# Mamba state-space scan and top-two expert feed-forward with layer norms

A Trainium2 kernel in raw Bass, and a series of changes to it. Each change is traced through the code, then its result is given.

The kernel normalises 8192 tokens in eight turns, picks two experts per token and scatters the rows, sorted by expert, into `sorted_x`. A main loop over 16 chunks of 8 state pairs then runs two pipelines side by side: the state-space scan (Pool multiplies in `inflow_of`, the vector engine scans and gates, TensorE projects and ScalarE applies the activations) and one expert tile per turn, which SP loads, TensorE, ScalarE and the vector engine compute, and Pool adds into `expert_d` with `scatter_y`. Expert results lag by two turns, use two `y_out` buffers, and take their row offsets from an eight-slot ring in `meta`. A final phase combines input, Mamba output and expert output into `out`. All order between engines comes from explicit semaphores, several of which start with a seeded count.

## The inputs

The reference program's inputs, by name, type and shape:

~~~text
L0_attn_x: float32 [8, 1024, 256]
L0_attn_W_in: float32 [256, 512]
L0_attn_b_in: float32 [512]
L0_attn_conv_w: float32 [256, 1, 4]
L0_attn_conv_b: float32 [256]
L0_attn_W_bc: float32 [256, 32]
L0_attn_b_bc: float32 [32]
L0_attn_W_dt: float32 [256, 256]
L0_attn_b_dt: float32 [256]
L0_attn_A_log: float32 [256, 16]
L0_attn_D: float32 [256]
L0_attn_W_out: float32 [256, 256]
L0_attn_b_out: float32 [256]
L0_attn_ln_g: float32 [256]
L0_attn_ln_b: float32 [256]
L0_ffn_gate_w: float32 [256, 8]
L0_ffn_w1: float32 [8, 256, 512]
L0_ffn_b1: float32 [8, 512]
L0_ffn_ln1_g: float32 [8, 512]
L0_ffn_ln1_b: float32 [8, 512]
L0_ffn_w2: float32 [8, 512, 256]
L0_ffn_b2: float32 [8, 256]
L0_ffn_ln_g: float32 [256]
L0_ffn_ln_b: float32 [256]
~~~

## The kernel

This version passes the check below. Parts that the changes do not touch are left out, as marked.

~~~python
import numpy as np
import concourse.bass as bass
from concourse import mybir
from contextlib import ExitStack, contextmanager
ALU = mybir.AluOpType
ACT = mybir.ActivationFunctionType
AX = mybir.AxisListType
F32 = mybir.dt.float32
BF16 = mybir.dt.bfloat16
I32 = mybir.dt.int32
BATCH, SEQ, DIM, STATE, TAPS = 8, 1024, 256, 16, 4
EXPERTS, HIDDEN = 8, 512
P = 128
EPS = 1e-5
KD = DIM // P
KH = HIDDEN // P
TOKENS = BATCH * SEQ
ROW = DIM + 16
TOK = EXPERTS
RING = 8
TILES = TOKENS // P
CHUNK = 512
TPC = CHUNK // P
CHUNKS = TOKENS // CHUNK
PAIRS = STATE // 2
SORTED = 2 * TILES + EXPERTS
LAG = 2
AHEAD = 2
REGION = TILES + 1
FFN_TURNS = SORTED
MAMBA_TURNS = CHUNKS * PAIRS
LOADED = FFN_TURNS + 2
IDLE_BLOCKS = LOADED - 2 * TILES
BLOCKS = EXPERTS * REGION + IDLE_BLOCKS
GROUP = 8
TURNS = TILES // GROUP
PARTS = 3
BC = 2 * STATE
TASKS = [None, "gate0", None, "dt0", "dt1", None, "gate1", None]
BC_TURN = 2
CONV_TURN = 2
GATE_TURN = 6
DT_TAKEN = TASKS.index("dt1") + 1
END_BUFS = 4
CONSTS = 22 + 5
class Chain:
    def __init__(self, eng, sem):
        self.eng, self.sem, self.base, self.n = eng, sem, 0, 0
    def mark(self, ins):
        ins.then_inc(self.sem, 1)
        self.n += 1
    def wait(self):
        self.eng.wait_ge(self.sem, self.base + self.n)
    @contextmanager
    def turn(self, i, turns, per_turn):
        base, n = self.base, self.n
        self.base, self.n = base + n + i * per_turn, 0
        yield
        assert self.n == per_turn, (self.n, per_turn)
        self.base, self.n = base, n + turns * per_turn
def build_program(nc, x, W_in, b_in, conv_w, conv_b, W_bc, b_bc, W_dt, b_dt, A_log, D_skip, W_out, b_out,
# ... lines 62 to 64 left out
    xnT_d = nc.dram_tensor("xnT_d", [CHUNKS + 2, P, KD * CHUNK], F32).ap()
    ssm_d = nc.dram_tensor("ssm_d", [CHUNKS + 2, P, KD * CHUNK], F32).ap()
    sorted_x = nc.dram_tensor("sorted_x", [BLOCKS * P, ROW], F32).ap()
    expert_d = nc.dram_tensor("expert_d", [TOKENS + P, DIM], F32).ap()
    mamba_d = nc.dram_tensor("mamba_d", [TOKENS + CHUNK, DIM], F32).ap()
    B_rows_d = nc.dram_tensor("B_rows_d", [CHUNKS + 1, STATE, CHUNK], F32).ap()
    b1_parts_d = nc.dram_tensor("b1_parts_d", [PARTS, EXPERTS * HIDDEN], BF16).ap()
    b2_parts_d = nc.dram_tensor("b2_parts_d", [PARTS, EXPERTS * DIM], BF16).ap()
    ctx = ExitStack()
    with ctx:
        def sb(name, shape, dt=F32):
            return ctx.enter_context(nc.sbuf_tensor(name, shape, dt))
        def pb(name, shape):
            return ctx.enter_context(nc.psum_tensor(name, shape, F32))
        def sem(name):
            return ctx.enter_context(nc.semaphore(name))
# ... lines 81 to 114 left out
            def __init__(self, tensor, size):
                self.tensor, self.size, self.at = tensor, size, 0
            def take(self, *shape):
                n = int(np.prod(shape))
                v = self.tensor[:, self.at:self.at + n]
                self.at += n
                assert self.at <= self.size, (self.at, self.size)
                if len(shape) == 2:
                    return v.rearrange("p (a b) -> p a b", a=shape[0])
                if len(shape) == 3:
                    return v.rearrange("p (a b c) -> p a b c", a=shape[0], b=shape[1])
                return v
# ... lines 127 to 136 left out
        FIRST = -(-scan_area.at // ROW)
        FIRST_TURNS = -(-FIRST // GROUP)
        gate_silu.append(scan_area.take(KD, CHUNK))
        dt_sb.append(scan_area.take(KD, CHUNK))
        JOIN = KD * CHUNK + 1
# ... lines 142 to 179 left out
        h_last = sb("h_last", [P, KD, STATE])
        xin = sb("xin", [P, ROW])
        meta = sb("meta", [P, RING, ROW - DIM])
        meta_tok = meta[:, :, :].bitcast(I32)[:, :, TOK:TOK + 1]
        ffn_xT = sb("ffn_xT", [P, KD, P])
        h_norm = sb("h_norm", [P, HIDDEN])
        h_T = sb("h_T", [P, 2, KH, P])
        y_out = sb("y_out", [P, 2, DIM])
        stats = sb("stats", [P, GROUP, 6])
        turn_mv = sb("turn_mv", [P, GROUP, 2])
        hstats = sb("hstats", [P, 6])
        hmv = sb("hmv", [P, 2])
        hln = sb("hln", [P, 1])
        held = sb("held", [P, 1])
        hrs = sb("hrs", [P, 1])
        tiles_of, tiles_end, skipped = (sb(f"te{i}", [P, EXPERTS]) for i in range(3))
        psY = pb("psY", [P, KD * CHUNK])
        psC = pb("psC", [P, 2 * CHUNK])
        psB = pb("psB", [P, CHUNK])
        psH = pb("psH", [P, HIDDEN])
        psT = pb("psT", [P, HIDDEN])
        psX = pb("psX", [P, HIDDEN])
        psTr = [psH, psT]
        ssm_bank = [psC[:, 0:CHUNK], psC[:, CHUNK:], psB[:, :], psC[:, 0:CHUNK]]
        names = """gate_zero join_zero w_small w_in w_mamba w_ffn w_end biases_in pads_found pad_fill b_split b_split_out b_rows_in consts_pool zeros_ready
            zero_fill x_in ve_ready sqrt_ready xn_ready tr_ready T_copied logits_done xT_store0 xT_store1
            scores_ready exp_ready chosen_ready counts_ready logits_taken placed xn_kept tables_ready pad_ready xn_stored scattered_first scattered dve_chain A_exp diag_ready
            xT_loaded ssm_ready ssm_taken ssm_store0 ssm_store1 gate_ready xpad_free xpad_loaded gate_raw gate_done conv_ready xc_ready bc_ready
            bc_taken bc_rest_ready bc_mid_ready dt_ready bcp_ready soft_taken soft_exp soft_ready dtx_ready seed_done B_stored B_loaded0 B_loaded1 repC_ready
            exp_done dbx_done scan_done hC_done sum_done y_taken yT_ready y_gated out_ready mo_copied mo_stored
            xin_loaded xin_T xT_copied h_ready bn_done var_ready hln_ready rstd_ready norm_done hT_done gelu_done
            y_ready y_copied y_stored pool_consts
            e_bias e_xb e_chain e_var e_ln e_root e_scale e_norm e_gain e_sum""".split()
        names += [f"{n}{q}" for n in ("ex_in", "e_done", "e_store") for q in range(END_BUFS)]
        S = {n: sem(n) for n in names}
        block = ctx.enter_context(nc.Block())
        def column(v, k):
            return v.rearrange("(k p o) -> k p o", p=P, o=1)[k]
        def everywhere(v):
            return v.rearrange("(a n) -> a n", a=1).to_broadcast([P, v.shape[0]])
        small_loads = [
            (gate_sb[:, :, :], gate_w.rearrange("(k p) e -> p k e", p=P)),
            (A_sb[:, :, :], A_log.rearrange("(k p) n -> p k n", p=P)),
            (conv_w_sb[:, :, :], conv_w.rearrange("(k p) o t -> p k (o t)", p=P)),
            (b_out_rep[:, :], everywhere(b_out)),
        ]
        for dst, src, n in ((b_in_sb, b_in, 2 * KD), (conv_b_sb, conv_b, KD), (b_dt_sb, b_dt, KD), (D_sb, D_skip, KD)):
# ... lines 227 to 238 left out
        W_SMALL, W_MAMBA = 16 * len(small_loads), 16 * len(mamba_loads)
        W_FFN = 16 * (len(w1_loads) + len(w2_loads) + len(rep_loads))
        @block.sync
        def _(sp):
            for name in ["x_in", "mo_stored"] + [f"e_store{q}" for q in range(END_BUFS)]:
                sp.sem_inc(S[name], 16)
            for dst, src in ((bsplit[:, 0:32], b1), (bsplit[:, 32:48], b2)):
                sp.dma_start(dst, src.rearrange("e h -> (e h)").rearrange("(p c) -> p c", p=P)).then_inc(S["biases_in"], 16)
            def load_x(j):
                sp.wait_ge(S["x_in"], j * 16 + 16)
                sp.dma_start(xn_all[:, bass.ds(j * GROUP, GROUP), :],
                             x[bass.ds(j * (GROUP * P), GROUP * P), :].rearrange("(n p) d -> p n d", p=P)
                             ).then_inc(S["x_in"], 16)
            load_x(0)
            sp.dma_start(W_in_sb[:, :, :], W_in.rearrange("(k p) n -> p k n", p=P)).then_inc(S["w_in"], 16)
            with sp.Fori(1, TURNS) as j:
                load_x(j)
            for dst, src in mamba_loads:
# ... lines 257 to 270 left out
            sp.wait_ge(S["b_split"], 5)
            sp.dma_start(b1_parts_d.rearrange("r (p c) -> p r c", p=P), bsplit_bf[:, :, 0:32]).then_inc(S["b_split_out"], 16)
            sp.dma_start(b2_parts_d.rearrange("r (p c) -> p r c", p=P), bsplit_bf[:, :, 32:48]).then_inc(S["b_split_out"], 16)
            sp.wait_ge(S["b_split_out"], 32)
            sp.dma_start(b1_rows[:, :, :].rearrange("r e h -> r (e h)"), b1_parts_d).then_inc(S["b_rows_in"], 16)
            sp.dma_start(b2_rows[:, :, :].rearrange("r e h -> r (e h)"), b2_parts_d).then_inc(S["b_rows_in"], 16)
            for dst, src in w1_loads[w1_after:] + w2_loads[w2_after:]:
                sp.dma_start(dst, src).then_inc(S["w_ffn"], 16)
            def load_ssm(g):
                sp.wait_ge(S["xpad_free"], g + 1)
                sp.dma_start(xpad[:, :, TAPS - 1:], ssm_d[bass.ds(g, 1)].rearrange("o p (k t) -> p (o k) t", k=KD)
                             ).then_inc(S["xpad_loaded"], 16)
            sp.wait_ge(S["ssm_store0"], 16 + 16)
            load_ssm(0)
            sp.wait_ge(S["scattered_first"], 16 * 2 * FIRST)
            sp.wait_ge(S["xn_stored"], 16 * FIRST_TURNS)
            sp.wait_ge(S["xT_store0"], 16 + 16)
            sp.dma_start(xT_in, xnT_d[0].rearrange("p (k t) -> p k t", k=KD)).then_inc(S["xT_loaded"], 16)
            sp.wait_ge(S["pads_found"], 1)
            for e in range(EXPERTS):
                row = sp.value_load(pad_row[0:1, e:e + 1], min_val=0, max_val=EXPERTS * REGION * P - P)
                sp.dma_start(sorted_x[bass.ds(row, P), :], xin[:, :]).then_inc(S["pad_fill"], 16)
            sp.wait_ge(S["tables_ready"], 1)
            sp.wait_ge(S["xT_store0"], 16 * TURNS + 16)
            sp.wait_ge(S["xT_store1"], 16 * TURNS + 16)
            sp.wait_ge(S["ssm_store0"], 16 * TURNS + 16)
            sp.wait_ge(S["ssm_store1"], 16 * TURNS + 16)
            for dst, src in w1_loads[:w1_after] + w2_loads[:w2_after]:
                sp.dma_start(dst, src).then_inc(S["w_ffn"], 16)
            def load_tile(t, slot):
                row = sp.value_load(row_of[0:1, bass.ds(t, 1)], min_val=0, max_val=BLOCKS * P - P)
                if not (isinstance(t, int) and t == 0):
                    sp.wait_ge(S["xin_T"], t)
                sp.dma_start(xin[:, 0:DIM], sorted_x[bass.ds(row, P), 0:DIM]).then_inc(S["xin_loaded"], 16)
                sp.dma_start(meta[:, slot, :], sorted_x[bass.ds(row, P), DIM:]).then_inc(S["xin_loaded"], 16)
            def load_chunk(g):
                sp.dma_start(xT_in, xnT_d[bass.ds(g, 1)].rearrange("o p (k t) -> p (o k) t", k=KD)).then_inc(S["xT_loaded"], 16)
            def store_B(g):
                sp.wait_ge(S["bc_taken"], g + 1)
                sp.dma_start(B_rows_d[bass.ds(g, 1)].rearrange("o n t -> (o n) t"), bc_f[0:STATE, :]).then_inc(S["B_stored"], 16)
            def load_B(p, g, pr):
                if pr == 0:
                    sp.wait_ge(S["B_stored"], 16 * (g + 1))
                if not isinstance(p, int):
                    sp.wait_ge(S["dbx_done"], 2 * p)
                sp.dma_start(B_rep[pr % 2], B_rows_d[bass.ds(g, 1), 2 * pr:2 * pr + 2, :].to_broadcast([P, 2, CHUNK])
                             ).then_inc(S[f"B_loaded{pr % 2}"], 16)
            def store_mamba(c):
                sp.wait_ge(S["mo_copied"], c + 1)
                sp.dma_start(mamba_d[bass.ds(c * CHUNK, CHUNK), :].rearrange("(q p) d -> p q d", p=P),
                             mo_stage[:, :].rearrange("p (q d) -> p q d", d=DIM)).then_inc(S["mo_stored"], 16)
# ... lines 322 to 351 left out
            sp.wait_ge(S["xin_loaded"], 32 * LOADED)
            sp.wait_ge(S["y_stored"], 16 * (FFN_TURNS + LAG + 2))
            sp.wait_ge(S["xT_loaded"], 16 * (CHUNKS + 2))
            sp.wait_ge(S["xpad_loaded"], 16 * (CHUNKS + 2))
# ... lines 356 to 369 left out
            def store_pair(k, q):
                t0 = (k * END_BUFS + q) * (2 * P)
                sp.wait_ge(S[f"e_done{q}"], k + 1 + 1)
                sp.dma_start(out[bass.ds(t0, 2 * P), :].rearrange("(n p) d -> p n d", p=P), eo[q]).then_inc(S[f"e_store{q}"], 16)
# ... lines 374 to 384 left out
        def _(pool):
            pool.memset(y_out[:, :, :], 0.0).then_inc(S["zeros_ready"], 1)
            pool.memset(xin[:, :], 0.0).then_inc(S["pool_consts"], 1)
            pool.memset(meta[:, :, :], 0.0).then_inc(S["pool_consts"], 1)
            pool.memset(row_all[:, :, DIM + TOK:], 0.0).then_inc(S["pool_consts"], 1)
            pool.wait_ge(S["pool_consts"], 3)
            pool.iota(xin[:, DIM + TOK:DIM + TOK + 1].bitcast(I32), pattern=[[0, 1]], base=TOKENS, channel_multiplier=1
                      ).then_inc(S["pad_ready"], 1)
            pool.iota(meta_tok[:, :, 0], pattern=[[0, RING]], base=TOKENS, channel_multiplier=1).then_inc(S["pool_consts"], 1)
            pool.iota(row_tok, pattern=[[P, TILES]], base=0, channel_multiplier=1).then_inc(S["pool_consts"], 1)
            for k in range(2):
                pool.memset([ident, before][k][:, :], 0.0 if k == 0 else 1.0).then_inc(S["pool_consts"], 1)
            pool.memset(pick[:, :, :], 0.0).then_inc(S["pool_consts"], 1)
            pool.wait_ge(S["pool_consts"], 5 + 3)
            pool.affine_select(out=ident[:, :], in_=ident[:, :], compare_op=ALU.not_equal, fill=1.0, base=0,
                               pattern=[[-1, P]], channel_multiplier=1).then_inc(S["pool_consts"], 1)
            pool.affine_select(out=before[:, :], in_=before[:, :], compare_op=ALU.is_gt, fill=0.0, base=0,
                               pattern=[[1, P]], channel_multiplier=-1).then_inc(S["pool_consts"], 1)
            for r in range(PARTS):
                pool.wait_ge(S["pool_consts"], 5 + 5 + r)
                pool.affine_select(out=pick[:, :, :], in_=pick[:, :, :], compare_op=ALU.not_equal, fill=1.0,
                                   base=-(BC * r + STATE), pattern=[[-1, STATE], [0, P]], channel_multiplier=1
                                   ).then_inc(S["pool_consts"], 1)
            pool.memset(ones[:, :], 1.0).then_inc(S["pool_consts"], 1)
            pool.memset(ones_bf[:, :], 1.0).then_inc(S["pool_consts"], 1)
            pool.memset(eps_col[:, :], EPS).then_inc(S["pool_consts"], 1)
            pool.memset(half_neg[:, :], -0.5).then_inc(S["pool_consts"], 1)
            pool.memset(h_T[:, :, :, :], 0.0).then_inc(S["pool_consts"], 1)
            pool.memset(ones_e, 1.0).then_inc(S["pool_consts"], 1)
            pool.memset(not_first, 1.0).then_inc(S["pool_consts"], 1)
            pool.memset(expert_of[:, 0:AHEAD], 0).then_inc(S["pool_consts"], 1)
            for v, step in ((iota_e[:, :], 1), (iota_tile[:, :], P), (slots, 1), (row_next, REGION * P), (row_base, REGION * P)):
                pool.iota(v, pattern=[[step, v.shape[1]]], base=0, channel_multiplier=0,
                          allow_small_or_imprecise_dtypes=True).then_inc(S["pool_consts"], 1)
            pool.wait_ge(S["pool_consts"], CONSTS - 1)
            pool.memset(not_first[:, :, 0:1], 0.0).then_inc(S["pool_consts"], 1)
            for i in range(TILES):
                if i % GROUP == 0:
                    pool.wait_ge(S["xn_kept"], i // GROUP + 1 + 1)
                    pool.wait_ge(S["placed"], i // GROUP + 1)
                for k in range(2):
                    pool.indirect_dma_start(
                        out=sorted_x, out_offset=bass.IndirectOffsetOnAxis(ap=place[:, i, k:k + 1], axis=0),
                        in_=row_all[:, i, :], in_offset=None).then_inc(S["scattered_first" if i < FIRST else "scattered"], 16)
            pool.sem_inc(S["dbx_done"], 2)
            def scatter_y(slot, buf):
                pool.indirect_dma_start(out=expert_d, out_offset=bass.IndirectOffsetOnAxis(ap=meta_tok[:, slot, :], axis=0),
                                        in_=y_out[:, buf, :], in_offset=None, compute_op=ALU.add).then_inc(S["y_stored"], 16)
            def y_at_hand(u):
                pool.wait_ge(S["y_copied"], u + 1 + 1)
                pool.wait_ge(S["y_stored"], 16 * (u + 2))
            pool.wait_ge(S["zero_fill"], 16 * 6)
            scatter_y((-2 - LAG) % RING, 0)
            pool.wait_ge(S["scattered"], 16 * 2 * (TILES - FIRST))
            pool.wait_ge(S["xn_stored"], 16 * TURNS)
            pool.memset(gate_silu[1], 0.0).then_inc(S["gate_zero"], 1)
            pool.memset(h_sb[:, 2:4], 0.0).then_inc(S["gate_zero"], 1)
            for v in (decay_row, inflow_row):
                pool.memset(v[:, :, CHUNK:CHUNK + 1], 0.0).then_inc(S["join_zero"], 1)
            def inflow_of(s, n, k, g, chunk):
                par = n // 2 % 2
                pool.wait_ge(S[f"B_loaded{par}"], 16 * (chunk * (PAIRS // 2) + n // 4 + 1))
                pool.wait_ge(S["scan_done"], s + 2 - k)
                if n == 0:
                    pool.wait_ge(S["dtx_ready"], g + 1)
                pool.tensor_tensor(inflow[:, k], dtx, B_rep[par][:, k].rearrange("p (a t) -> p a t", a=1).to_broadcast([P, KD, CHUNK]),
                                   ALU.mult).then_inc(S["dbx_done"], 1)
            for k in range(2):
                inflow_of(k, k, k, 0, 0)
            with pool.Fori(0, BATCH) as b:
                for half in range(2):
                    for pr in range(PAIRS):
                        c = b * 2 + half
                        s = c * STATE + pr * 2
                        chunk = c + (pr + 1) // PAIRS
                        y_at_hand(c * PAIRS + pr - 1)
                        inflow_of(s + 2, (pr * 2 + 2) % STATE, 0, c + 1, chunk)
                        inflow_of(s + 3, (pr * 2 + 3) % STATE, 1, c + 1, chunk)
                        scatter_y((pr - 1 - LAG) % RING, (pr - 1) % 2)
            for u in range(MAMBA_TURNS - 1, FFN_TURNS + LAG):
                y_at_hand(u)
                scatter_y((u - LAG) % RING, u % 2)
            pool.wait_ge(S["y_stored"], 16 * (FFN_TURNS + LAG + 2))
            pool.wait_ge(S["mo_stored"], 16 * (CHUNKS + 1) + 16)
            pool.wait_ge(S["xT_loaded"], 16 * (CHUNKS + 2))
            pool.wait_ge(S["exp_done"], CHUNKS * STATE + 2)
            pool.wait_ge(S["dbx_done"], CHUNKS * STATE + 2 + 2)
            pool.wait_ge(S["w_end"], 16 * len(end_loads))
            pool.tensor_tensor(e_b0, e_b0, e_b1, ALU.add).then_inc(S["e_bias"], 1)
            pool.wait_ge(S["e_bias"], 1)
            for u in range(TILES // 2):
                q, k = u % END_BUFS, u // END_BUFS
                pool.wait_ge(S[f"ex_in{q}"], 48 * (k + 1))
                if k > 0:
                    pool.wait_ge(S["e_sum"], u - END_BUFS + 1)
# ... lines 480 to 482 left out
        def _(act):
            for name in ("xT_store0", "xT_store1", "ssm_store0", "ssm_store1"):
                act.sem_inc(S[name], 16)
            for dst, src in small_loads:
                act.dma_start(dst, src).then_inc(S["w_small"], 16)
            act.wait_ge(S["pool_consts"], CONSTS)
            def root_of(j):
                act.wait_ge(S["ve_ready"], j + 1)
                nc.scalar.activation(rstd[:, bass.ds(j * GROUP, GROUP)], mean_var[:, bass.ds(j * GROUP, GROUP), 1],
                                     ACT.Sqrt, bias=eps_col[:, 0:1]).then_inc(S["sqrt_ready"], 1)
            def exp_of(j):
                act.wait_ge(S["scores_ready"], j + 1)
                nc.scalar.activation(probs, scratch, ACT.Exp).then_inc(S["exp_ready"], 1)
# ... lines 496 to 507 left out
            def keep(j):
# ... lines 509 to 512 left out
                if not isinstance(j, int):
                    act.wait_ge(S["xn_stored"], 16 * j)
                act.dma_start(expert_d[bass.ds(j * (GROUP * P), GROUP * P), :].rearrange("(n p) d -> p n d", p=P),
                              xn_all[:, bass.ds(j * GROUP, GROUP), :]).then_inc(S["xn_stored"], 16)
            def take_ssm(j):
                for i in range(2 * KD):
# ... lines 519 to 554 left out
            def copy_xT(t):
                act.wait_ge(S["xin_T"], t + 1)
                if isinstance(t, int) and t == 0:
                    act.wait_ge(S["y_ready"], 1)
                else:
                    act.wait_ge(S["y_ready"], t)
                    act.wait_ge(S["h_ready"], t)
                nc.scalar.activation(ffn_xT[:, :, :], psX[:, 0:KD * P].rearrange("p (k t) -> p k t", k=KD), ACT.Copy
                                     ).then_inc(S["xT_copied"], 1)
            def copy_y(u, slot, buf, e):
                act.wait_ge(S["y_ready"], u + 1)
                act.wait_ge(S["y_stored"], u * 16 + 16)
                nc.scalar.activation(y_out[:, buf, :], psX[:, DIM:2 * DIM], ACT.Copy, scale=meta[:, slot, bass.ds(e, 1)]
                                     ).then_inc(S["y_copied"], 1)
            def expert(t):
                return act.value_load(expert_of[0:1, bass.ds(t + AHEAD, 1)], min_val=0, max_val=EXPERTS - 1)
            def hidden_root(u):
                act.wait_ge(S["var_ready"], u + 1)
                nc.scalar.activation(hln[:, :], hmv[:, 1:2], ACT.Ln, bias=eps_col[:, 0:1]).then_inc(S["hln_ready"], 1)
                act.wait_ge(S["hln_ready"], u + 1)
                nc.scalar.activation(hrs[:, :], hln[:, :], ACT.Exp, scale=-0.5).then_inc(S["rstd_ready"], 1)
            def gelu(u, buf, e):
                act.wait_ge(S["hT_done"], u + 1 + 1)
                for k in range(KH):
                    a = nc.scalar.activation(h_T[:, buf, k, :], psT[:, k * P:(k + 1) * P], ACT.Gelu,
                                             scale=g1_T[:, bass.ds(e * KH + k, 1)], bias=be1_T[:, bass.ds(e * KH + k, 1)])
                a.then_inc(S["gelu_done"], 1)
            def with_exp():
                nc.scalar.preload_act_table_set("natural_log_exp_and_others")
            def with_gelu():
                nc.scalar.preload_act_table_set("gelu_and_others")
            def take(name, g, par):
                hd = int(name[-1]) if name[-1].isdigit() else 0
                if name[:4] == "gate":
                    act.wait_ge(S["gate_ready"], 2 * g + hd + 1)
                    nc.scalar.activation(gate_silu[par][:, hd], psB[:, :], ACT.Identity, bias=b_in_sb[:, KD + hd:KD + hd + 1]
                                         ).then_inc(S["gate_raw"], 1)
                elif name == "bc":
                    if not isinstance(g, int):
                        act.wait_ge(S["B_stored"], 16 * g)
                    act.wait_ge(S["bc_ready"], g + 1)
                    nc.scalar.activation(bc_f, psB[0:PARTS * BC, :], ACT.Identity, bias=b_bc_sb[:, 0:1])
                    nc.scalar.activation(bc_parts[par], psB[0:PARTS * BC, :], ACT.Identity, bias=b_bc_sb[:, 0:1]
                                         ).then_inc(S["bc_taken"], 1)
                elif name[:2] == "dt":
                    act.wait_ge(S["dt_ready"], 2 * g + hd + 1)
                    nc.scalar.activation(mid[:, hd], psB[:, :], ACT.Abs, bias=b_dt_sb[:, hd:hd + 1])
                    nc.scalar.activation(dt_sb[par][:, hd], psB[:, :], ACT.Relu, bias=b_dt_sb[:, hd:hd + 1]
                                         ).then_inc(S["soft_taken"], 1)
            def bc_middle(g, par):
                act.wait_ge(S["bc_rest_ready"], g + 1)
                nc.scalar.activation(bc_mid, bc_rest, ACT.Copy)
                nc.scalar.activation(bc_parts[par][BC:2 * BC, :], bc_rest[BC:2 * BC, :], ACT.Copy).then_inc(S["bc_mid_ready"], 1)
            def conv_silu(g):
                act.wait_ge(S["conv_ready"], g + 1)
                nc.scalar.activation(x_conv, mid, ACT.Silu).then_inc(S["xc_ready"], 1)
            def copy_sum(c):
                act.wait_ge(S["sum_done"], c * PAIRS + 2)
                act.wait_ge(S["mo_stored"], c * 16 + 16)
                nc.scalar.activation(y_sb[:, :, :], psY[:, :].rearrange("p (q d) -> p q d", q=TPC), ACT.Copy
                                     ).then_inc(S["y_taken"], 1)
            def gate_silu_of(g, par):
                act.wait_ge(S["gate_raw"], 2 * g + 2)
                nc.scalar.activation(gate_silu[par], gate_silu[par], ACT.Silu).then_inc(S["gate_done"], 1)
            def soft_exp(g):
                act.wait_ge(S["soft_taken"], 2 * g + 2)
                nc.scalar.activation(mid, mid, ACT.Exp, scale=-1.0).then_inc(S["soft_exp"], 1)
            def soft_ln(g):
                act.wait_ge(S["soft_exp"], g + 1)
                nc.scalar.activation(mid, mid, ACT.Ln, bias=1.0).then_inc(S["soft_ready"], 1)
            act.wait_ge(S["scattered_first"], 16 * 2 * FIRST)
            act.wait_ge(S["xn_stored"], 16 * FIRST_TURNS)
            for name in ("gate0", "gate1"):
                take(name, 0, 0)
            conv_silu(0)
            with_exp()
            take("bc", 0, 0)
            bc_middle(0, 0)
            take("dt0", 0, 0)
            take("dt1", 0, 0)
            soft_exp(0)
            soft_ln(0)
            act.wait_ge(S["gate_zero"], 2)
            act.sem_inc(S["gate_done"], 1)
            for k in range(2):
                decay_of(k, k, k, 0, 0)
            copy_xT(0)
            with act.Fori(0, BATCH) as b:
                for half in range(2):
                    for pr in range(PAIRS):
                        c = b * 2 + half
                        u = c * PAIRS + pr
                        s = c * STATE + pr * 2
                        g, ahead = c + 1, 1 - half
                        state = [(pr * 2 + 2 + k) % STATE for k in range(2)]
                        par = half if pr < PAIRS - 1 else ahead
                        e, e_y = expert(u), expert(u - LAG)
                        if pr == 0:
                            copy_sum(c)
# ... lines 654 to 656 left out
                        copy_xT(u + 1)
                        if pr > 0 and TASKS[pr - 1] is not None:
                            take(TASKS[pr - 1], g, ahead)
                        if pr == BC_TURN + 3:
# ... lines 661 to 664 left out
                        with_gelu()
                        copy_y(u, (pr - LAG) % RING, pr % 2, e_y)
                        gelu(u, pr % 2, e)
                        if pr == BC_TURN + 1:
# ... lines 669 to 686 left out
            def root(k, off):
                q = off % END_BUFS
                act.wait_ge(S["e_var"], k * END_BUFS + off + 1)
                nc.scalar.activation(enm[q], emv[q][:, :, :, 1], ACT.Ln, bias=eps_col[:, 0:1]).then_inc(S["e_ln"], 1)
                act.wait_ge(S["e_ln"], k * END_BUFS + off + 1)
                nc.scalar.activation(ers[q], enm[q], ACT.Exp, scale=-0.5).then_inc(S["e_root"], 1)
# ... lines 693 to 700 left out
            def copy_out(k, off):
                q, n = off % END_BUFS, k + off // END_BUFS
                act.wait_ge(S["e_sum"], k * END_BUFS + off + 1)
                act.wait_ge(S[f"e_store{q}"], 16 * n + 16)
                nc.scalar.activation(eo[q], psY[:, q % 2 * CHUNK:(q % 2 + 1) * CHUNK].rearrange("p (t d) -> p t d", t=2), ACT.Copy
                                     ).then_inc(S[f"e_done{q}"], 1)
            PAIRS_E = TILES // 2
# ... lines 708 to 722 left out
        def _(pe):
            for name, ahead in (("tr_ready", 1), ("sum_done", 2), ("hT_done", 1)):
                pe.sem_inc(S[name], ahead)
            pe.wait_ge(S["pool_consts"], CONSTS)
            pe.wait_ge(S["w_small"], W_SMALL)
            def logits_of(j, q):
# ... lines 729 to 736 left out
            RANKS_AFTER = GROUP - 3
# ... lines 738 to 766 left out
            def ranks(j):
                pe.wait_ge(S["chosen_ready"], j + 1)
                n = GROUP * EXPERTS
                nc.tensor.matmul(psY[:, 0:n], before[:, :], scratch.rearrange("p t e -> p (t e)"), start=True, stop=True)
                nc.tensor.matmul(psY[:, CHUNK:CHUNK + n], ones[:, :], scratch.rearrange("p t e -> p (t e)"), start=True, stop=True
                                 ).then_inc(S["counts_ready"], 1)
# ... lines 773 to 777 left out
            def transpose_x(t):
# ... lines 779 to 781 left out
                if not (isinstance(t, int) and t < 2):
                    pe.wait_ge(S["y_copied"], t - 1 + 1)
                for k in range(KD):
                    m = nc.tensor.transpose(psX[:, k * P:(k + 1) * P], xin[:, k * P:(k + 1) * P], ident[:, :])
                m.then_inc(S["xin_T"], 1)
            def transpose_h(u):
                pe.wait_ge(S["norm_done"], u + 1 + 1)
                pe.wait_ge(S["gelu_done"], u + 1)
                for k in range(KH):
                    m = nc.tensor.transpose(psT[:, k * P:(k + 1) * P], h_norm[:, k * P:(k + 1) * P], ident[:, :])
                m.then_inc(S["hT_done"], 1)
            def expert(t):
                return pe.value_load(expert_of[0:1, bass.ds(t + AHEAD, 1)], min_val=0, max_val=EXPERTS - 1)
# ... lines 795 to 802 left out
            def down(u, buf, e):
                pe.wait_ge(S["y_copied"], u + 1 + 1 + 1)
                pe.wait_ge(S["gelu_done"], u + 1 + 1)
                for k in range(KH):
                    nc.tensor.matmul(psX[:, DIM:2 * DIM], h_T[:, buf, k, :], w2_sb[:, bass.ds(e, 1), k, :].rearrange("p o d -> p (o d)"),
                                     start=(k == 0), stop=False)
                nc.tensor.matmul(psX[:, DIM:2 * DIM], ones_bf[:, :], b2_rows[:, bass.ds(e, 1), :].rearrange("p o d -> p (o d)"),
                                 start=False, stop=True).then_inc(S["y_ready"], 1)
            def spread_C(s, n, k, par, g):
                if n == 0:
# ... lines 813 to 841 left out
            def project(dst, weights, src, done):
                for k in range(KD):
                    m = nc.tensor.matmul(dst, weights[k], src[:, k], start=(k == 0), stop=(k == KD - 1))
                m.then_inc(S[done], 1)
# ... lines 846 to 856 left out
            def wait_taken(name, g):
                sem_of, count = {"gate0": ("gate_raw", 2 * g + 1), "gate1": ("gate_raw", 2 * g + 2),
                                 "bc": ("bc_taken", g + 1),
                                 "dt0": ("soft_taken", 2 * g + 1), "dt1": ("soft_taken", 2 * g + 2)}[name]
                pe.wait_ge(S[sem_of], count)
            def project_out(c):
# ... lines 863 to 867 left out
                m.then_inc(S["out_ready"], 1)
            pe.wait_ge(S["ssm_taken"], 2 * KD * TURNS)
            order = ["gate0", "gate1", "bc", "dt0", "dt1"]
            for at, name in enumerate(order):
# ... lines 872 to 882 left out
            for k in range(KD):
                m = nc.tensor.transpose(psX[:, DIM + k * P:DIM + (k + 1) * P], ident[:, :], ident[:, :])
            m.then_inc(S["y_ready"], 1)
            pe.wait_ge(S["w_ffn"], W_FFN)
            pe.wait_ge(S["b_rows_in"], 32)
# ... lines 888 to 955 left out
        def _(dve):
            V = nc.vector
            chain = Chain(dve, S["dve_chain"])
            one = lambda v, shape: v.to_broadcast(shape)
            def hold():
                V.memset(held[:, :], 0.0)
# ... lines 962 to 971 left out
            def step(ins):
                chain.mark(ins)
                chain.wait()
# ... lines 975 to 1046 left out
            V.memset(xpad[:, :, 0:TAPS - 1], 0.0).then_inc(S["xpad_free"], 1)
            dve.wait_ge(S["pool_consts"], CONSTS)
            STEPS_B = 1 + 3 + 2 * 6 + 2 + 4 + 6 + 4
            statistics(0)
# ... lines 1051 to 1073 left out
            def keep_last(u, n):
                buf = 2 * (n // 2 % 2)
                dve.wait_ge(S["scan_done"], 2 * u + 2 + 2)
                chain.mark(V.tensor_copy(h_last[:, :, n:n + 2].rearrange("p h n -> p n h"), h_sb[:, buf:buf + 2, :, CHUNK - 1]))
            def times_C(u, n, k, half):
# ... lines 1079 to 1084 left out
                V.tensor_tensor(h, h, psC[:, k * CHUNK:(k + 1) * CHUNK].rearrange("p (a t) -> p a t", a=1)
                                .to_broadcast([P, KD, CHUNK]), ALU.mult).then_inc(S["hC_done"], 1)
            def hidden_stats(u):
                dve.wait_ge(S["h_ready"], u + 1)
# ... lines 1089 to 1092 left out
            def hidden_norm(u):
                dve.wait_ge(S["rstd_ready"], u + 1)
                dve.wait_ge(S["hT_done"], u + 1)
                V.tensor_scalar(h_norm[:, :], psH[:, :], hmv[:, 0:1], hrs[:, 0:1], ALU.subtract, ALU.mult
                                ).then_inc(S["norm_done"], 1)
            def pad_left(zero):
                if zero:
                    V.memset(xpad[:, :, 0:TAPS - 1], 0.0).then_inc(S["xpad_free"], 1)
                else:
                    V.tensor_copy(xpad[:, :, 0:TAPS - 1], xpad[:, :, CHUNK:]).then_inc(S["xpad_free"], 1)
# ... lines 1103 to 1121 left out
            def bc_residue(g, par):
                dve.wait_ge(S["bc_taken"], g + 1)
                V.tensor_tensor(bc_rest, bc_f, bc_parts[par], ALU.subtract).then_inc(S["bc_rest_ready"], 1)
            def bc_lowest(g, par):
                dve.wait_ge(S["bc_rest_ready"], g + 1)
                dve.wait_ge(S["bc_mid_ready"], g + 1)
                V.tensor_tensor(bc_parts[par][2 * BC:, :], bc_rest[2 * BC:, :], bc_mid[2 * BC:, :], ALU.subtract
                                ).then_inc(S["bcp_ready"], 1)
            def finish_dt(g, par):
                dve.wait_ge(S["soft_ready"], g + 1)
                chain.mark(V.tensor_tensor(dt_sb[par], dt_sb[par], mid, ALU.add))
                chain.wait()
                dve.wait_ge(S["dbx_done"], g * STATE + 2)
                V.tensor_tensor(dtx, dt_sb[par], x_conv, ALU.mult).then_inc(S["dtx_ready"], 1)
            def gate(c, par):
                dve.wait_ge(S["yT_ready"], c + 1)
                dve.wait_ge(S["gate_done"], c + 1)
                V.tensor_tensor(gated, psY[:, :].rearrange("p (a t) -> p a t", a=KD), gate_silu[par], ALU.mult
                                ).then_inc(S["y_gated"], 1)
            dve.wait_ge(S["w_small"], W_SMALL)
            for hd in range(KD):
                V.tensor_scalar(diagD[:, hd, :], ident[:, :], D_sb[:, hd:hd + 1], None, ALU.mult).then_inc(S["diag_ready"], 1)
            for hd in range(KD):
                convolve(0, hd)
            pad_left(False)
            scores(TURNS - 1)
            choices(TURNS - 1)
            places(TURNS - 1)
            V.tensor_copy(pad_row[:, :], row_next[0:1, :]).then_inc(S["pads_found"], 1)
            step(V.tensor_tensor(row_base[:, :], row_next[:, :], row_base[:, :], ALU.subtract))
            step(V.tensor_tensor(in_use, row_base[:, :].rearrange("p (e o) -> p e o", o=1).to_broadcast([P, EXPERTS, TILES]),
                                 iota_tile[:, :].rearrange("p (o t) -> p o t", o=1).to_broadcast([P, EXPERTS, TILES]), ALU.is_gt))
            step(V.tensor_reduce(tiles_of[:, :], in_use, AX.X, ALU.add))
            step(V.tensor_tensor_scan(tiles_end[:, :], ones_e, tiles_of[:, :], 0.0, ALU.mult, ALU.add))
            step(V.tensor_scalar(skipped[:, :], tiles_of[:, :], -1.0, float(REGION), ALU.mult, ALU.add))
            shape = [1, LOADED, EXPERTS]
            along = lambda v: v[0:1, :].rearrange("p (o e) -> p o e", o=1).to_broadcast(shape)
            step(V.tensor_tensor(slot_cmp[0:1], slots[0:1, :].rearrange("p (t o) -> p t o", o=1).to_broadcast(shape),
                                 along(tiles_end), ALU.is_ge))
            step(V.tensor_reduce(expert_f[0:1, :], slot_cmp[0:1], AX.X, ALU.add))
            step(V.tensor_scalar(expert_f[0:1, :], expert_f[0:1, :], float(EXPERTS - 1), None, ALU.min))
            step(V.tensor_copy(expert_of[:, AHEAD:], expert_f[0:1, :]))
            step(V.tensor_tensor(slot_cmp[0:1], slot_cmp[0:1], along(skipped), ALU.mult))
            step(V.tensor_reduce(block_f[0:1, :], slot_cmp[0:1], AX.X, ALU.add))
            step(V.tensor_tensor(block_f[0:1, :], block_f[0:1, :], slots[0:1, :], ALU.add))
            step(V.tensor_scalar(block_f[0:1, :], block_f[0:1, :], float(P), None, ALU.mult))
            V.tensor_copy(row_of[:, :], block_f[0:1, :]).then_inc(S["tables_ready"], 1)
            bc_residue(0, 0)
            bc_lowest(0, 0)
            finish_dt(0, 0)
            dve.wait_ge(S["seed_done"], 1)
            dve.wait_ge(S["scattered"], 16 * 2 * (TILES - FIRST))
            dve.wait_ge(S["xn_stored"], 16 * TURNS)
            dve.wait_ge(S["join_zero"], 2)
            PER_CHUNK = KD * TAPS - 1 + 1
            with dve.Fori(0, BATCH) as b:
                with chain.turn(b, BATCH, 2 * PER_CHUNK + PAIRS):
                    for half in range(2):
                        for pr in range(PAIRS):
                            c = b * 2 + half
                            u = c * PAIRS + pr
                            g, ahead = c + 1, 1 - half
                            scan_of(u, pr * 2, 0, half)
                            scan_of(u, pr * 2 + 1, 1, half)
                            if half == 0:
                                keep_last(u, pr * 2)
                            hidden_stats(u)
                            if pr == 1:
# ... lines 1190 to 1206 left out
            copy_mo(CHUNKS)
            with dve.Fori(MAMBA_TURNS, FFN_TURNS) as u:
                hidden_stats(u)
                hidden_norm(u)
# ... lines 1211 to 1213 left out
            def sums(k, off):
# ... lines 1215 to 1217 left out
                for t in range(2):
                    e_chain.mark(V.scalar_tensor_tensor(emo[q][:, t, :], ex[q][:, t, :], rstd[:, bass.ds(tile + t, 1)],
                                                        emo[q][:, t, :], ALU.mult, ALU.add))
                for t in range(2):
                    e_chain.mark(V.bn_stats(estats[q][:, t, 1, :], er1[q][:, t, :]))
# ... lines 1223 to 1231 left out
            def scales(k, off):
                q = off % END_BUFS
                dve.wait_ge(S["e_root"], k * END_BUFS + off + 1)
                V.scalar_tensor_tensor(enm[q], emv[q][:, :, :, 0], -1.0, ers[q], ALU.mult, ALU.mult).then_inc(S["e_scale"], 1)
            def gains(k, off):
                q = off % END_BUFS
# ... lines 1238 to 1241 left out
            PAIRS_E = TILES // 2
            PER_PAIR = 2 + 4
# ... lines 1244 to 1258 left out
_INS = ['L0_attn_x', 'L0_attn_W_in', 'L0_attn_b_in', 'L0_attn_conv_w', 'L0_attn_conv_b', 'L0_attn_W_bc', 'L0_attn_b_bc',
# ... lines 1260 to 1262 left out
def kernel(**inputs):
# ... lines 1264 to 1269 left out
    for name in _INS:
        a = _np.ascontiguousarray(inputs[name])
        arrays[name] = a
        args.append(nc.dram_tensor(name, a.shape, _mybir.dt.from_np(a.dtype), kind="ExternalInput").ap())
    args.append(nc.dram_tensor("out", (BATCH, SEQ, DIM), F32, kind="ExternalOutput").ap())
# ... lines 1275 to 1278 left out
~~~

## The check

Each version is built for the chip and then run in the instruction-level simulator with its race detector on. The run must end, and the outputs must be finite and agree with the reference within bounds. A version can fail by a data race (a PSUM bank conflict among them), a semaphore race, a deadlock, NaN or inf, wrong values, a read of memory that it has not written, or a refusal by the build. The simulator fills memory that was never written with NaN and refuses most reads of bytes that still belong to an earlier tile.

## Change 1, to the kernel above

~~~diff
--- before.py
+++ after.py
@@ -192,6 +192,7 @@
         hln = sb("hln", [P, 1])
         held = sb("held", [P, 1])
         hrs = sb("hrs", [P, 1])
+        pool_held = sb("pool_held", [P, 1])
         tiles_of, tiles_end, skipped = (sb(f"te{i}", [P, EXPERTS]) for i in range(3))
         psY = pb("psY", [P, KD * CHUNK])
         psC = pb("psC", [P, 2 * CHUNK])
@@ -208,7 +209,7 @@
             bc_taken bc_rest_ready bc_mid_ready dt_ready bcp_ready soft_taken soft_exp soft_ready dtx_ready seed_done B_stored B_loaded0 B_loaded1 repC_ready
             exp_done dbx_done scan_done hC_done sum_done y_taken yT_ready y_gated out_ready mo_copied mo_stored
             xin_loaded xin_T xT_copied h_ready bn_done var_ready hln_ready rstd_ready norm_done hT_done gelu_done
-            y_ready y_copied y_stored pool_consts
+            y_ready y_copied y_held y_stored pool_consts
             e_bias e_xb e_chain e_var e_ln e_root e_scale e_norm e_gain e_sum""".split()
         names += [f"{n}{q}" for n in ("ex_in", "e_done", "e_store") for q in range(END_BUFS)]
         S = {n: sem(n) for n in names}
@@ -433,8 +434,15 @@
             def y_at_hand(u):
                 pool.wait_ge(S["y_copied"], u + 1 + 1)
                 pool.wait_ge(S["y_stored"], 16 * (u + 2))
+                if not isinstance(u, int):
+                    pool.wait_ge(S["y_held"], u + 2)
+                    pool.tensor_tensor(pool_held[:, :], half_neg[:, :], half_neg[:, :], ALU.mult).then_inc(S["y_held"], 1)
+            pool.sem_inc(S["y_held"], 2)
             pool.wait_ge(S["zero_fill"], 16 * 6)
-            scatter_y((-2 - LAG) % RING, 0)
+            for k in range(2):
+                if k > 0:
+                    pool.wait_ge(S["y_stored"], 16 * k)
+                scatter_y((k - 2 - LAG) % RING, k)
             pool.wait_ge(S["scattered"], 16 * 2 * (TILES - FIRST))
             pool.wait_ge(S["xn_stored"], 16 * TURNS)
             pool.memset(gate_silu[1], 0.0).then_inc(S["gate_zero"], 1)
@@ -457,11 +465,11 @@
                         c = b * 2 + half
                         s = c * STATE + pr * 2
                         chunk = c + (pr + 1) // PAIRS
-                        y_at_hand(c * PAIRS + pr - 1)
                         inflow_of(s + 2, (pr * 2 + 2) % STATE, 0, c + 1, chunk)
                         inflow_of(s + 3, (pr * 2 + 3) % STATE, 1, c + 1, chunk)
-                        scatter_y((pr - 1 - LAG) % RING, (pr - 1) % 2)
-            for u in range(MAMBA_TURNS - 1, FFN_TURNS + LAG):
+                        y_at_hand(c * PAIRS + pr)
+                        scatter_y((pr - LAG) % RING, pr % 2)
+            for u in range(MAMBA_TURNS, FFN_TURNS + LAG):
                 y_at_hand(u)
                 scatter_y((u - LAG) % RING, u % 2)
             pool.wait_ge(S["y_stored"], 16 * (FFN_TURNS + LAG + 2))
~~~

The change issues each turn's `scatter_y` in that same turn, after the `inflow_of` calls, seeds two scatters before the loop instead of one, and adds a small Pool multiply into `pool_held`, counted by `y_held`. Two things are to be checked: whether the seeds bring `y_stored` and `y_held` to the counts waited for, and whether `copy_y` for a turn needs nothing that Pool issues after that turn's `y_at_hand`.

Only `scatter_y` raises `y_stored`, by 16 a call. The seed loop calls it for slots 4 and 5 of `meta` and buffers 0 and 1, the second behind `pool.wait_ge(S["y_stored"], 16 * k)`, so the count reaches 32. Ahead of `y_at_hand(u)` stand 2 + u scatters, which give exactly `16 * (u + 2)`. `pool.sem_inc(S["y_held"], 2)` plus u multiplies give the `u + 2` asked of `y_held`, and each write of `pool_held` follows the one before. In total 2 + 128 + 10 = 140 scatters match `FFN_TURNS + LAG + 2`.

After the waits of `y_at_hand(u)` Pool issues the multiply, scatter u and the `inflow_of` pair of turn u + 1. `copy_y` asks for `u * 16 + 16`, that is u + 1 scatters, and u + 2 precede the wait. Those u + 1 include scatter u - 2, the last reader of buffer `u % 2`. The products for turn u's scans, states 2u and 2u + 1, left Pool in turn u - 1 or before the loop. The `g * STATE + 2` in `finish_dt` is supplied by the pair at `pr` = 6. Nothing on the way to `copy_y` waits for Pool's later work: the passing kernel above has `y_at_hand(u)` ahead of scatter u and of the same `inflow_of` pair too.

Verdict: it passes the check.

Result: the version passed the check.

## Change 2, to the kernel above

~~~diff
--- before.py
+++ after.py
@@ -434,7 +434,7 @@
                 pool.wait_ge(S["y_copied"], u + 1 + 1)
                 pool.wait_ge(S["y_stored"], 16 * (u + 2))
             pool.wait_ge(S["zero_fill"], 16 * 6)
-            scatter_y((-2 - LAG) % RING, 0)
+            scatter_y(0, 0)
             pool.wait_ge(S["scattered"], 16 * 2 * (TILES - FIRST))
             pool.wait_ge(S["xn_stored"], 16 * TURNS)
             pool.memset(gate_silu[1], 0.0).then_inc(S["gate_zero"], 1)
~~~

The change makes the `scatter_y` issued ahead of the loop take its row offsets from slot 0 of `meta` instead of slot `(-2 - LAG) % RING`. Two things are to be checked: whether the offsets this scatter reads are the padding rows written by the `iota` into `meta_tok`, and whether `load_tile`'s first write to slot 0 of `meta` is ordered against that read.

`pool.iota(meta_tok[:, :, 0], pattern=[[0, RING]], base=TOKENS, channel_multiplier=1)` writes one column into all eight slots: partition p holds 8192 + p, a padding row of `expert_d`, which has `TOKENS + P` rows. It is the fourth increment of `pool_consts`, so Pool's wait at `CONSTS - 1` covers it before `scatter_y` is reached. Slot 0 holds padding offsets until tile 0 replaces them.

`scatter_y(0, 0)` is a DMA, and only `y_stored` reaching 16 reports that its offsets have been read. Slot 0 belongs to tile 0: `copy_y` takes tile u - `LAG` from slot `(pr - LAG) % RING`. In `load_tile` the line `sp.wait_ge(S["xin_T"], t)` is skipped when `t` is the integer 0, so the write to `meta[:, slot, :]` has no wait there. SP's printed waits ahead, among them `pads_found`, `tables_ready` and the store counts, are not raised by any `scatter_y`.

The first `copy_y`, which does wait for 16, stands behind `copy_xT(0)`, and that needs tile 0 loaded already. With `y_stored` still 0, SP may overwrite slot 0 while the scatter reads it: a data race on `meta`.

Verdict: it fails with a data race.

Result: the version failed with a data race.

~~~text
RaceCondition: Single-core race (core 0)
WRITE(meta) without proper synchronization with prior op READ(meta) that updates y_stored to 16, but this WRITE only waited on y_stored >= 0. The current op is SDMA packets on HWDGE queue of SP (qSPDynamicHW) engines 0,1,2,3,4,5,6,7,8,9,10,11,12,13,14,15 (#60 on engine 0).
Prior Instruction I-1699 :  PL DMACopy out=[dt.float32@expert_d_set:[[256, 8320], [1, 256]]] in=[dt.float32@y_out_set:[[512, 128], [1, 256]], dt.int32@meta_set+8:[[128, 128], [1, 1]], R[Pool_last_index_1697]] queue=qPoolDynamic mode=Copy oob_is_err=True cce_op=AluOpType.add single_packet=False ant_dge_precooked=False  update:S[y_stored]+=16
[cut]
~~~

## Change 3, to the kernel above

~~~diff
--- before.py
+++ after.py
@@ -457,11 +457,11 @@
                         c = b * 2 + half
                         s = c * STATE + pr * 2
                         chunk = c + (pr + 1) // PAIRS
-                        y_at_hand(c * PAIRS + pr - 1)
                         inflow_of(s + 2, (pr * 2 + 2) % STATE, 0, c + 1, chunk)
                         inflow_of(s + 3, (pr * 2 + 3) % STATE, 1, c + 1, chunk)
-                        scatter_y((pr - 1 - LAG) % RING, (pr - 1) % 2)
-            for u in range(MAMBA_TURNS - 1, FFN_TURNS + LAG):
+                        y_at_hand(c * PAIRS + pr)
+                        scatter_y((pr - LAG) % RING, pr % 2)
+            for u in range(MAMBA_TURNS, FFN_TURNS + LAG):
                 y_at_hand(u)
                 scatter_y((u - LAG) % RING, u % 2)
             pool.wait_ge(S["y_stored"], 16 * (FFN_TURNS + LAG + 2))
~~~

The change moves each turn's `y_at_hand` after the `inflow_of` calls, where `scatter_y` already stands, and makes both serve that turn's result instead of the previous one, with the later loop starting at `MAMBA_TURNS`. Two things are to be checked: whether the scatters issued before each `y_at_hand` can bring `y_stored` to the count it asks for, and whether `copy_y` for a turn needs nothing Pool issues after that turn's `y_at_hand`.

Only `scatter_y` raises `y_stored`, by 16 a call. One call stands ahead of the loop, `scatter_y((-2 - LAG) % RING, 0)`, so the loop starts with 16. Turn u issues two `inflow_of`, then `y_at_hand(u)`, then its own scatter. Ahead of `y_at_hand(u)` there are 1 + u scatters, worth 16 * (u + 1), while the wait asks for `16 * (u + 2)`. At u = 0 that is 16 against 32.

`copy_y` asks for `u * 16 + 16`. The seed and scatters 0 to u - 1 supply it, and all of them precede `y_at_hand(u)`, so `copy_y` of turn 0 finds its 16 and this place holds.

The circle closes inside Pool. The wait for 32 holds back turn 0's scatter, the next scatter in the same stream and the one that would add the missing 16. Around it the rest stops: `copy_y` of turn 1 needs 32, and the products for states 4 and 5 belong to Pool's turn 1, so the scans of turn 2 lack an operand. The closing total, 1 + 128 + 10 = 139 scatters against 140, is short too, but turn 0 is met first.

Verdict: it deadlocks.

Result: the version deadlocked.

~~~text
DeadlockException: Deadlock detected!
simulate(): machine quiescent with 10 timeline(s) still parked — deadlock:
  Core 0: PL waits for an instruction of its own.
  The program has branches, so an instruction said to be still to come may never run.
  Core 0: PL is stuck at I-1745 (RegisterMove, just before kernel.py:431): y_stored (Sem191) is 16 and must be >= 32. PL I-1746 (DMACopy, kernel.py:431) would add 16, but comes 1 instruction after this wait, on the same engine; 25 more instructions would add to it.
  Core 0: SP is stuck at I-9226 (FusedRegOps, just before kernel.py:316): dbx_done (Sem168) is 6 and must be >= 8. PL I-1732 (TensorTensor, kernel.py:450) adds 1 on each pass of its loop, and PL is stuck in that loop at I-1745; 31 more instructions would add to it.
[cut]
~~~

## Change 4, to the kernel above

~~~diff
--- before.py
+++ after.py
@@ -1171,7 +1171,6 @@
             finish_dt(0, 0)
             dve.wait_ge(S["seed_done"], 1)
             dve.wait_ge(S["scattered"], 16 * 2 * (TILES - FIRST))
-            dve.wait_ge(S["xn_stored"], 16 * TURNS)
             dve.wait_ge(S["join_zero"], 2)
             PER_CHUNK = KD * TAPS - 1 + 1
             with dve.Fori(0, BATCH) as b:
~~~

The change removes the vector engine's wait for `xn_stored` to reach `16 * TURNS` ahead of its main loop. Two things are to be checked: whether the wait for `join_zero` to reach 2 implies that every store counted by `xn_stored` has finished, and whether every vector write into bytes of `xn_all` that those later stores read comes after a wait that covers them.

Pool raises `join_zero` once for each `pool.memset(v[:, :, CHUNK:CHUNK + 1], 0.0)`, over `decay_row` and `inflow_row`: two increments, so a wait for 2 needs both memsets complete. Ahead of them in Pool's stream stands `pool.wait_ge(S["xn_stored"], 16 * TURNS)`, which is 128, the eight stores of `keep` at 16 each. Pool cannot issue either memset before that count, so `dve.wait_ge(S["join_zero"], 2)` implies that all eight stores have finished.

No vector instruction stands between the removed line and the `join_zero` wait. Every vector write of the loop therefore still follows all eight stores, including writes into the entries taken from `scan_area` after `FIRST` was fixed.

Vector work ahead of the removed line was never ordered by it. The last of that work, `bc_residue(0, 0)`, `bc_lowest(0, 0)` and `finish_dt(0, 0)`, uses entry 0 of the paired buffers and waits for `bc_taken`, `bc_mid_ready` and `soft_ready`. ACT raises those behind its own `act.wait_ge(S["xn_stored"], 16 * FIRST_TURNS)`. The order of vector writes against the stores is unchanged, and one wait fewer closes no circle.

Verdict: it passes the check.

Result: the version passed the check.
